# A change to a kernel

A Trainium2 kernel in Tile. Each change is traced through the code before it is run; then its result is given, and at the end why.

## The inputs

From the reference program:

~~~python
kernel_name = 'mk_conv_seq_d2_conv_nchw256_6d8f5b'
~~~

The reference program's inputs, by name, type and shape:

~~~text
x: float32 [4, 256, 64, 64]
L0_conv_wq: float32 [32, 256]
L0_conv_bq: float32 [32]
L0_conv_wk: float32 [32, 256]
L0_conv_bk: float32 [32]
L0_conv_wv: float32 [256, 256]
L0_conv_bv: float32 [256]
L0_conv_gamma: float32 [1]
L1_conv_gn1_w: float32 [256]
L1_conv_gn1_b: float32 [256]
L1_conv_f_w: float32 [96, 256]
L1_conv_f_b: float32 [96]
L1_conv_v_w: float32 [96, 256]
L1_conv_v_b: float32 [96]
L1_conv_proj_w: float32 [256, 96]
L1_conv_proj_b: float32 [256]
L1_conv_sim_alpha: float32 []
L1_conv_sim_beta: float32 []
L1_conv_ls1: float32 [256]
L1_conv_gn2_w: float32 [256]
L1_conv_gn2_b: float32 [256]
L1_conv_mlp_w1: float32 [1024, 256]
L1_conv_mlp_b1: float32 [1024]
L1_conv_mlp_w2: float32 [256, 1024]
L1_conv_mlp_b2: float32 [256]
L1_conv_ls2: float32 [256]
L1_conv_dw_w: float32 [256]
L1_conv_dw_g: float32 [256]
L1_conv_dw_b: float32 [256]
L1_conv_dw_m: float32 [256]
L1_conv_dw_v: float32 [256]
L1_conv_pw_w: float32 [256, 256]
L1_conv_pw_g: float32 [256]
L1_conv_pw_b: float32 [256]
L1_conv_pw_m: float32 [256]
L1_conv_pw_v: float32 [256]
~~~

## The kernel

This version passes the check below. Parts that the changes do not touch are left out, as marked.

~~~python
from contextlib import ExitStack
import concourse.bass as bass
import concourse.tile as tile
from concourse import mybir
from concourse.masks import make_identity
from concourse._compat import with_exitstack
F32 = mybir.dt.float32
AF = mybir.ActivationFunctionType
ALU = mybir.AluOpType
AX = mybir.AxisListType
P = 128
B, C, H, W = 4, 256, 64, 64
N = H * W
KC = C // P
NB = 512
NBLK = N // NB
XT = 1024
D = 32
HEADS, HD = 4, 24
ED = HEADS * HD
HID = 4 * C
GN_EPS = 1e-5
BN_EPS = 1e-3
L2_EPS = 1e-12
RG, GRP = 4, N // NB
LEAD, SLOTS = 10, 10
PC = [
# ... lines 28 to 30 left out
PV = {"b1": 0, "f_b": 8, "bq": 9, "bk": 10, "alpha": 11, "beta": 12, "gamma": 13}
NPV = 14
K_H4, K_H64, K_BD, K_POOL = 0, 4, 68, 164
NK = 676
# ... lines 35 to 52 left out
):
    nc = tc.nc
    PSUM = bass.MemoryType.PSUM
    const = ctx.enter_context(tc.tile_pool(name="const", bufs=1))
    big = ctx.enter_context(tc.tile_pool(name="big", bufs=1))
    spool = ctx.enter_context(tc.tile_pool(name="spool", bufs=N // XT + SLOTS))
    swap = ctx.enter_context(tc.tile_pool(name="swap", bufs=1))
    work = ctx.enter_context(tc.tile_pool(name="work", bufs=2))
    small = ctx.enter_context(tc.tile_pool(name="small", bufs=2))
    ps_s = ctx.enter_context(tc.tile_pool(name="ps_s", bufs=2, space=PSUM))
    ps_a = ctx.enter_context(tc.tile_pool(name="ps_a", bufs=1, space=PSUM))
    ps_m = ctx.enter_context(tc.tile_pool(name="ps_m", bufs=2, space=PSUM))
    dram = ctx.enter_context(tc.tile_pool(name="dram", bufs=2, space=bass.MemoryType.DRAM))
    def everywhere(dst, rows, name):
        d = dram.tile([NB], F32, tag="row", name=f"row_{name}")
        nc.sync.dma_start(out=d.rearrange("(a b) -> a b", b=D), in_=rows)
        nc.sync.dma_start(out=dst, in_=d.partition_broadcast(P))
    def load_x(b, t):
        xb = x[b].rearrange("(k p) h w -> p k (h w)", p=P)
        xt = spool.tile([P, KC, XT], F32, tag="s", name=f"x_{b}_{t}")
        for k in range(KC):
            nc.sync.dma_start(out=xt[:, k, :], in_=xb[:, k, t * XT : (t + 1) * XT])
        return xt
    def loaded(name, ap, shape):
        t = const.tile(shape, F32, name=name)
        nc.sync.dma_start(out=t, in_=ap)
        return t
    wqk_s = const.tile([P, KC, 2, D], F32, name="wqk_s")
# ... lines 81 to 83 left out
    bqk_s = const.tile([P, 2], F32, name="bqk_s")
# ... lines 85 to 90 left out
    gbv = const.tile([P, KC], F32, name="gbv")
# ... lines 92 to 95 left out
    pool_w = const.tile([P, 8, 32], F32, name="pool_w")
# ... lines 97 to 101 left out
    def load_mix(b):
        own_w["mix"] = swap.tile([P, KC, 2, 2 * ED + 32], F32, tag="mix", name=f"mix_{b}")
        for f in range(2):
            nc.sync.dma_start(
                out=own_w["mix"][:, :, f, 16 : 16 + 2 * ED],
                in_=wfv.rearrange("(k p) m -> p k m", p=P),
            )
    load_mix("first")
    fvb = const.tile([P, 2 * ED], F32, name="fvb")
    nc.sync.dma_start(out=fvb[:, ED:], in_=v_b.partition_broadcast(P))
    wproj_s = const.tile([ED + 1, C], F32, name="wproj_s")
# ... lines 113 to 116 left out
    ident = const.tile([P, P], F32, name="ident")
    make_identity(nc, ident)
    ones = const.tile([P, P], F32, name="ones")
    nc.gpsimd.memset(ones, 1.0)
    avg = const.tile([P, P], F32, name="avg")
    nc.gpsimd.memset(avg, 1.0 / P)
    left = const.tile([P, P], F32, name="left")
    nc.vector.tensor_tensor(left, ident, avg, ALU.subtract)
    rank = const.tile([P, 4], F32, name="rank")
    for m in range(4):
        nc.gpsimd.memset(rank[:, m : m + 1], 4.0 - m)
    def par(name, k=None):
        i = PC.index(name)
        return pc_s[:, :, i] if k is None else pc_s[:, k, i : i + 1]
    def pvc(name, p=P, off=0):
        i = PV[name] + off
        return pv_s[:p, i : i + 1]
    def rsqrt(dst, src, eps, meanwhile=lambda: None):
        nc.vector.tensor_scalar(dst, src, eps, None, ALU.add)
        nc.scalar.activation(dst, dst, AF.Sqrt)
        meanwhile()
        nc.vector.reciprocal(dst, dst)
    dw_d = const.tile([P, KC], F32, name="dw_d")
    dw_e = const.tile([P, KC], F32, name="dw_e")
    pw_s = const.tile([P, KC], F32, name="pw_s")
    pw_e = const.tile([P, KC], F32, name="pw_e")
    lsb1 = const.tile([P, KC], F32, name="lsb1")
    ab = const.tile([P, 2], F32, name="ab")
    wf_t = const.tile([ED, C], F32, name="wf_t")
    fb_w = pv_s[:ED, PV["f_b"] : PV["f_b"] + 1].to_broadcast([ED, P])
    def load_mlp(b):
        w1_s = own_w["w1"] = swap.tile([P, KC, HID], F32, tag="w1", name=f"w1_{b}")
        w2_s = own_w["w2"] = swap.tile([P, HID // P, C], F32, tag="w2", name=f"w2_{b}")
        nc.sync.dma_start(out=w1_s, in_=w1.rearrange("(k p) m -> p k m", p=P))
        nc.sync.dma_start(out=w2_s, in_=w2.rearrange("(k p) m -> p k m", p=P))
        own_w["q"] = [
            w1_s[:, k, h * HID // 2 : (h + 1) * HID // 2] for k in range(KC) for h in range(2)
        ]
    def turn_mlp():
        _, w_cd, _, w_d = own_w["q"]
        nc.gpsimd.tensor_tensor(w_cd, w_cd, w_d, ALU.add)
        nc.gpsimd.tensor_scalar(w_d, w_d, -1.0, None, ALU.mult)
    def derived():
# ... lines 160 to 168 left out
        nc.vector.tensor_tensor(lsb1, par("ls2"), par("mlp_b2"), ALU.mult)
# ... lines 170 to 173 left out
        tps = ps_m.tile([P, NB], F32, tag="m", name="wf_p")
# ... lines 175 to 181 left out
    gab = const.tile([P, 2 * KC], F32, name="gab")
    probe = const.tile([P, 1], F32, name="probe")
    nc.gpsimd.memset(probe, 1.0)
    def table(f):
        nc.scalar.activation(probe, probe, f)
    def group_norm(b, which, stats, fill, meanwhile=lambda: None):
        nm = f"{which}_{b}"
        mv = small.tile([P, 2], F32, tag="mv", name=f"mv_{nm}")
        nc.vector.bn_aggr(mv, stats.rearrange("p i s -> p (i s)"))
        ps1 = ps_a.tile([P, NB], F32, tag="a0", name=f"gnm_{nm}")
        nc.tensor.matmul(ps1[:, 0:1], left, mv[:, 0:1], start=True, stop=True)
        nc.tensor.matmul(ps1[:, 1:2], avg, mv[:, 0:1], start=True, stop=True)
        fill(1)
        dv = small.tile([P, 2], F32, tag="dv", name=f"dv_{nm}")
        nc.vector.tensor_copy(dv, ps1[:, 0:2])
        nc.vector.scalar_tensor_tensor(
            mv[:, 1:2], dv[:, 0:1], dv[:, 0:1], mv[:, 1:2], ALU.mult, ALU.add
        )
        nc.vector.tensor_scalar(dv[:, 1:2], dv[:, 1:2], -1.0, None, ALU.mult)
        ps2 = ps_a.tile([P, NB], F32, tag="a1", name=f"gnv_{nm}")
        nc.tensor.matmul(ps2[:, 0:1], avg, mv[:, 1:2], start=True, stop=True)
        rstd = small.tile([P, 1], F32, tag="rstd", name=f"rstd_{nm}")
        rsqrt(rstd, ps2[:, 0:1], GN_EPS, meanwhile)
        fill(3 if which == "gn1" else 1)
        if which == "gn2":
            table(AF.Gelu_apprx_tanh)
        ga = small.tile([P, KC], F32, tag="ga", name=f"ga_{nm}")
        gb = small.tile([P, KC], F32, tag="gb", name=f"gb_{nm}")
        nc.vector.tensor_scalar(ga, par(f"{which}_w"), rstd, None, ALU.mult)
        nc.vector.scalar_tensor_tensor(gb, ga, dv[:, 1:2], par(f"{which}_b"), ALU.mult, ALU.add)
        return ga, gb
    def block(tiles, k, nb):
        o = (nb % 2) * NB
        return tiles[nb // 2][:, k, o : o + NB]
    class Parts:
        pass
    def attention(b, xs):
        own = {}
        stats = small.tile([P, 2 * NBLK, 6], F32, tag="stats", name=f"st1_{b}")
        cells = small.tile([P, KC, NBLK, 4], F32, tag="cells", name=f"cells_{b}")
        qs, slots, mxs, accs, tops, rdens, ts = {}, {}, {}, {}, {}, {}, {}
        def k_half(i):
            if i == 0:
                own["k"] = big.tile([P, GRP, P], F32, tag="k", name=f"k_{b}")
            ps = ps_m.tile([P, 2, 2, P], F32, tag="m", name=f"kp_{b}_{i}")
# ... lines 227 to 243 left out
        def v_half(i):
            if i == 0:
                own["v"] = big.tile([P, N // P, C], F32, tag="v", name=f"v_{b}")
            if i % 2 == 0:
                vps[0] = ps_m.tile([P, 2, C], F32, tag="m", name=f"vp_{b}_{i // 2}")
# ... lines 249 to 259 left out
        def v_pair(i):
            v_half(2 * i)
            v_half(2 * i + 1)
        def q_four(i):
            ps = ps_m.tile([P, NB], F32, tag="m", name=f"qp_{b}_{i}")
# ... lines 265 to 273 left out
            own["q"] = work.tile([P, NB], F32, tag="q4", bufs=1, name=f"q4_{b}_{i}")
            nc.scalar.activation(own["q"], ps, AF.Identity, bias=bqk_s[:, 0:1])
        def q_block(nb, dma=nc.scalar):
            qs[nb] = work.tile([P, NB], F32, tag="q", name=f"q_{b}_{nb}")
            r = nb % 4
            for g in range(RG):
                dma.dma_start(
                    out=qs[nb][g * D : (g + 1) * D], in_=own["q"][r * D : (r + 1) * D]
                )
        def score(u, hooks=None, later=None):
            nb, g = divmod(u, GRP)
            q_s, k_s = qs[nb], own["k"]
            pool, tag = (swap, "w1") if u % (SLOTS + 1) == SLOTS else (spool, "s")
            s = slots[u] = pool.tile([P, RG, NB], F32, tag=tag, name=f"s_{b}_{u}")
            halves = [
                ps_s.tile([P, 2, NB], F32, tag="s", name=f"sc_{b}_{u}_{h}") for h in range(2)
            ]
            for r in range(RG):
                rows = slice(r * D, (r + 1) * D)
                nc.tensor.matmul(
                    halves[r // 2][:, r % 2, :], k_s[rows, g, :], q_s[rows, :], start=True, stop=True
                )
            if g == 0:
                tops[nb] = work.tile([P, 2, NB], F32, tag="top", bufs=1, name=f"top_{b}_{nb}")
            top = tops[nb]
            if hooks is not None:
                nc.scalar.copy(s[:, 0:2, :], halves[0])
                hooks.append(lambda: nc.scalar.copy(s[:, 2:4, :], halves[1]))
                for h in range(1 if g == 0 else 0, 2):
                    for i in range(2):
                        later.append(
                            lambda h=h, i=i: nc.vector.tensor_tensor(
                                top[:, i], s[:, i] if g == 0 else top[:, i], s[:, 2 * h + i], ALU.max
                            )
                        )
                return
            nc.scalar.copy(s[:, 0:2, :], halves[0])
            if g == 0:
                nc.vector.tensor_tensor(top, halves[1], s[:, 0:2, :], ALU.max)
            else:
                nc.vector.tensor_tensor(top, halves[1], top, ALU.max)
            nc.scalar.copy(s[:, 2:4, :], halves[1])
            if g:
                nc.vector.tensor_tensor(top, halves[0], top, ALU.max)
        def fold(nb):
            top = tops[nb]
            nc.vector.tensor_tensor(top[:, 0], top[:, 0], top[:, 1], ALU.max)
        def across(nb, tag="w2"):
            top = tops.pop(nb)
            tp = ps_m.tile([P, 4, P], F32, tag="m", name=f"tt_{b}_{nb}")
            for j in range(4):
                nc.tensor.transpose(tp[:, j, :], top[:, 0, j * P : (j + 1) * P], ident)
            mx = small.tile([P, 4], F32, tag="mx", name=f"mx_{b}_{nb}")
            nc.vector.tensor_reduce(mx, tp, AX.X, ALU.max)
            dg = work.tile([P, 4, P], F32, tag=tag, bufs=1, name=f"dg_{b}_{nb}")
            nc.vector.tensor_tensor(
                dg,
                ident.unsqueeze(1).to_broadcast([P, 4, P]),
                mx.unsqueeze(2).to_broadcast([P, 4, P]),
                ALU.mult,
            )
            return dg
        def spare():
            if "w2" not in own:
                own["w2"] = swap.tile([P, 7, P], F32, tag="w2", name=f"few_{b}")
                nc.gpsimd.memset(own["w2"][:, :3], 0.0)
            return own["w2"]
        def reduced(src, flipped, low, op):
            nc.vector.transpose(flipped, src)
# ... lines 343 to 346 left out
            for r in range(4):
                nc.vector.tensor_copy(four[:, r], low[r * D : (r + 1) * D, :16])
            one = low[:D, 3 * D : 4 * D]
            nc.vector.tensor_reduce(
                one[:, :16], low[:D, D : D + 64].rearrange("p (r c) -> p c r", r=4), AX.X, op
            )
            return one
        def rows(one, low, dst, name):
            nc.vector.transpose(low[:D, :D], one)
            everywhere(dst, low[:16, :D], name)
        def highest(nb):
            top = tops.pop(nb)
            low = spare()[:, nb % 2]
            one = reduced(top[:, 0], top[:, 1], low, ALU.max)
            mb = work.tile([P, NB], F32, tag="w2", bufs=1, name=f"mr_{b}_{nb}")
            rows(one, low, mb, f"mx_{b}_{nb}")
            return mb
        def known(nb, mb):
            mxs[nb] = ps_m.tile([P, NB], F32, tag="m", name=f"mb_{b}_{nb}")
            nc.scalar.copy(mxs[nb], mb)
        def spread(nb, dg):
            mxs[nb] = ps_m.tile([P, NB], F32, tag="m", name=f"mb_{b}_{nb}")
            nc.tensor.matmul(
                mxs[nb], ones, dg.rearrange("p j n -> p (j n)"), start=True, stop=True
            )
        def exps(u):
            nb, g = divmod(u, GRP)
            s = slots[u]
            if g == 0:
                accs[nb] = work.tile([P, 2, NB], F32, tag="acc", bufs=1, name=f"acc_{b}_{nb}")
            acc = accs[nb]
            for h in range(2):
                sh = s[:, 2 * h : 2 * h + 2, :]
                nc.vector.tensor_tensor(
                    sh, sh, mxs[nb].unsqueeze(1).to_broadcast([P, 2, NB]), ALU.subtract
                )
                nc.scalar.activation(sh, sh, AF.Exp)
            if g == 0:
                nc.gpsimd.tensor_tensor(acc, s[:, 0:2], s[:, 2:4], ALU.add)
            else:
                for h in range(2):
                    nc.gpsimd.tensor_tensor(acc, acc, s[:, 2 * h : 2 * h + 2], ALU.add)
        def weigh(u, av, quarter):
            g = u % GRP
            for c in range(KC):
                nc.tensor.matmul(
                    av[c],
                    own["v"][:, RG * g + quarter, c * P : (c + 1) * P],
                    slots[u][:, quarter, :],
                    start=(g == 0 and quarter == 0),
                    stop=(g == GRP - 1 and quarter == RG - 1),
                )
        def gather(nb):
            acc = accs.pop(nb)
            rdens[nb] = work.tile([P, NB], F32, tag="rden", bufs=1, name=f"rden_{b}_{nb}")
            nc.gpsimd.tensor_tensor(rdens[nb], acc[:, 0], acc[:, 1], ALU.add)
        def clear(nb, av):
            ts[nb] = work.tile([P, KC, NB], F32, tag="t", bufs=1, name=f"t_{b}_{nb}")
            nc.scalar.activation(ts[nb][:, 0], av[0], AF.Identity, scale=pvc("gamma"))
            nc.vector.tensor_scalar(ts[nb][:, 1], av[1], pvc("gamma"), None, ALU.mult)
        def total(nb):
            few = spare()
            low = few[:, 2]
            flipped = few[:, 3:].rearrange("p a n -> p (a n)")
            one = reduced(rdens[nb], flipped, low, ALU.add)
            nc.vector.reciprocal(one[:, :16], one[:, :16])
            rows(one, low, rdens[nb], f"rd_{b}_{nb}")
        def add(nb):
            t_s, rden = ts.pop(nb), rdens.pop(nb)
            nc.gpsimd.tensor_tensor(
                t_s, t_s, rden.unsqueeze(1).to_broadcast([P, KC, NB]), ALU.mult
            )
            o = (nb % 2) * NB
            yb = xs[nb // 2][:, :, o : o + NB]
            nc.gpsimd.tensor_tensor(yb, yb, t_s, ALU.add)
        def seen(nb):
            for c in range(KC):
                nc.vector.bn_stats(stats[:, 2 * nb + c, :], block(xs, c, nb))
        def pooled(nb):
            o = (nb % 2) * NB
            nc.vector.tensor_reduce(
                cells[:, :, nb, :],
                xs[nb // 2][:, :, o : o + NB].rearrange("p k (h a w) -> p k a h w", h=8, a=4),
                AX.XY,
                ALU.add,
            )
        units = NBLK * GRP
        half = {}
        def alone():
            k_half(0)
# ... lines 437 to 441 left out
            for u in range(GRP):
                if u == RG - 1:
                    k_half(1)
                hooks, maxima = [], []
                score(u, hooks, maxima)
                for f in hooks + maxima:
                    f()
                v_pair(u + 4)
            fold(0)
            for i in range(GRP + 4, GRP + 6):
                v_pair(i)
            half["dg"] = across(0)
            v_pair(GRP + 6)
            spread(0, half["dg"])
            v_pair(GRP + 7)
            exps(0)
            score(GRP)
        def maximum():
            half["dg"] = across(0, "rden")
        def first():
            spread(0, half["dg"])
        at = {(u, 0): u + LEAD for u in range(units - LEAD)}
        if b:
            for i in range(6):
                del at[i, 0]
            at.update({divmod((14 * i + 10) // 5, RG): GRP + i for i in range(8)})
        else:
            for i in range(6):
                del at[i, 0]
            at.update({divmod(3 * i + 2, RG): GRP + 1 + i for i in range(7)})
        def due(u, quarter):
            p = at.get((u, quarter))
            if p is not None:
                score(p)
                if p % GRP == GRP - 1:
                    fold(p // GRP)
        def weighting(ahead, fill, early):
            mb, av = None, None
            biased = {u: (i // KC, i % KC) for i, u in enumerate((3, 4, 5, 6, 20, 28, 36, 44))}
            for u in range(units):
                nb, g = divmod(u, GRP)
                more = nb + 1 < NBLK
                if g == 0:
                    av = [
                        ps_a.tile([P, NB], F32, tag=f"a{c}", name=f"av{c}_{b}_{nb}")
                        for c in range(KC)
                    ]
                if g + 1 < GRP:
                    exps(u + 1)
                else:
                    gather(nb)
                p = u + LEAD
# ... lines 494 to 499 left out
                if p - units > 1:
                    ahead()
                if g == GRP - 1 and more:
                    exps(u + 1)
                weigh(u, av, 0)
# ... lines 505 to 516 left out
                weigh(u, av, 2)
                if g == GRP - 2 and more:
                    known(nb + 1, mb)
                due(u, 3)
                if g == GRP - 3 and more:
                    mb = highest(nb + 1)
                weigh(u, av, 3)
                if u == 1:
                    early()
                if u in biased:
                    t, c = biased[u]
# ... lines 528 to 530 left out
                if u == 2 * GRP + 1:
                    q_four(1)
                if g == 3 and nb + 2 < NBLK:
                    q_block(nb + 2)
                if g == GRP - 1 and more:
                    clear(nb, av)
            nb = NBLK - 1
            table(AF.Sqrt)
            den = ps_m.tile([P, NB], F32, tag="m", name=f"den_{b}_{nb}")
# ... lines 540 to 548 left out
            t_s = work.tile([P, KC, NB], F32, tag="t", bufs=1, name=f"t_{b}_{nb}")
            rec = t_s[:, 1, :P]
            nc.vector.reciprocal(rec, den[:, :P])
            inv = ps_m.tile([P, NB], F32, tag="m", name=f"inv_{b}_{nb}")
            for j in range(4):
                nc.tensor.matmul(
                    inv[:, j * P : (j + 1) * P],
                    ident[:, j * D : j * D + 1].to_broadcast([P, P]),
                    rec,
                    start=True,
                    stop=True,
                )
            rden = rdens[nb]
            nc.scalar.copy(rden, inv)
            fill(6)
            for c in range(KC):
                yb = block(xs, c, nb)
                nc.vector.tensor_tensor(t_s[:, c], av[c], rden, ALU.mult)
                nc.vector.scalar_tensor_tensor(
                    yb, t_s[:, c], pvc("gamma"), yb, ALU.mult, ALU.add
                )
            seen(nb)
            return stats, cells, lambda: pooled(nb)
        parts = Parts()
        parts.xs, parts.alone, parts.weighting = xs, alone, weighting
        parts.score, parts.fold, parts.q_block = score, fold, q_block
        parts.maximum, parts.first, parts.exps = maximum, first, exps
        parts.projections = [lambda i=i: v_half(i) for i in range(N // P)]
        parts.projections[26:26] = [lambda: k_half(0), lambda: q_four(0), lambda: k_half(1)]
        return parts
    h64_q = h64[:ED].rearrange("p (q h m) -> p q h m", q=4, h=HEADS)
    def cluster(b, ys, stats, cells, rest, fill, gelu):
        pool = small.tile([P, KC, 4, 4], F32, tag="pool", bufs=1, name=f"pool_{b}")
        def pooling():
            rest()
            rows = cells.rearrange("p k (r two) a -> p k r two a", two=2)
            nc.vector.tensor_tensor(pool, rows[:, :, :, 0], rows[:, :, :, 1], ALU.add)
            nc.vector.tensor_scalar(pool, pool, 1.0 / 256, None, ALU.mult)
        ga, gb = group_norm(b, "gn1", stats, fill, pooling)
        xns, mix = {}, own_w["mix"]
        def norm(nb):
            xns[nb] = xn = work.tile(
                [P, KC, NB], F32, tag=("t", "acc")[nb % 2], bufs=1, name=f"xn1_{b}_{nb}"
            )
            for k in range(KC):
                dst = xn[:, k, :].rearrange("p (f h w) -> p f h w", f=2, h=8)
                src = block(ys, k, nb).rearrange("p (h f w) -> p f h w", h=8, f=2)
                a, s = ga[:, k : k + 1], gb[:, k : k + 1]
                if nb < 2 and k == 0:
                    nc.vector.tensor_scalar(dst, src, a, s, ALU.mult, ALU.add)
                else:
                    nc.scalar.activation(dst, src, AF.Identity, scale=a, bias=s)
        for k in range(KC):
# ... lines 602 to 604 left out
        pcen = ps_a.tile([P, NB], F32, tag="a0", name=f"pcen_{b}")
# ... lines 606 to 613 left out
        cen = small.tile([P, 2, 2, 2, 2], F32, tag="cen", bufs=1, name=f"cen_{b}")
# ... lines 615 to 623 left out
        scr = work.tile([P, 2 * NB], F32, tag="top", bufs=1, name=f"scr_{b}")
# ... lines 625 to 639 left out
        wc = ps_a.tile([P, 4, 64], F32, tag="a1", name=f"wc_{b}")
        lens = ps_a.tile([P, NB], F32, tag="a0", name=f"len_{b}")
# ... lines 642 to 656 left out
        dot_b = small.tile([P, 64], F32, tag="dotb", bufs=1, name=f"dotb_{b}")
# ... lines 658 to 660 left out
        vf = [
            spool.tile([P, 2, 4, 2 * ED], F32, tag="s", name=f"vf_{b}_{i}") for i in range(4)
        ]
        prns = [small.tile([P, 64], F32, tag="prn", name=f"prn_{b}_{f}") for f in range(2)]
        sgs = [
            work.tile([P, NB // 2], F32, tag=f"w{f}", bufs=1, name=f"sg_{b}_{f}") for f in range(2)
        ]
        sim = spool.tile([P, 8, 4, 32], F32, tag="s", name=f"sim_{b}")
        nc.gpsimd.memset(sim[:, :, :, 16:], 0.0)
        nc.gpsimd.memset(sim[:, :, :, 16:17], 1.0)
        def folded(t):
            return t.rearrange("p (q j s) -> p q j s", q=2, j=8)
        def quad(t):
            return t.rearrange("p (c m) -> p c m", m=4)
        def over_m(t):
            return t.unsqueeze(2).to_broadcast([P, 64, 4])
        def similar(f, meanwhile=lambda: None):
            sg = sgs[f]
            rsqrt(prns[f], prns[f], L2_EPS, meanwhile)
            table(AF.Gelu_apprx_tanh)
            nc.vector.tensor_tensor(quad(sg), quad(sg), over_m(prns[f]), ALU.mult)
            nc.scalar.activation(sg, sg, AF.Tanh, scale=ab[:, 0:1], bias=ab[:, 1:2])
            if f == 0:
                gelu(0)
                table(AF.Sqrt)
        def largest(f):
            sg, o, best = sgs[f], oh[:, f * 256 : (f + 1) * 256], bests[f]
            nc.vector.tensor_scalar(sg, sg, 0.5, 0.5, ALU.mult, ALU.add)
            nc.vector.tensor_reduce(best, quad(sg), AX.X, ALU.max)
            nc.vector.tensor_tensor(quad(o), quad(sg), over_m(best), ALU.is_equal)
            nc.vector.tensor_tensor(
                quad(o), quad(o), rank.unsqueeze(1).to_broadcast([P, 64, 4]), ALU.mult
            )
        def weights(f):
            sg, o, best = sgs[f], oh[:, f * 256 : (f + 1) * 256], bests[f]
            nc.vector.tensor_reduce(best, quad(o), AX.X, ALU.max)
            nc.vector.tensor_tensor(quad(o), quad(o), over_m(best), ALU.is_equal)
            own = slice(2 * f, 2 * f + 2)
            s = sim[:, :, own, :16].rearrange("p j q s -> p q j s")
            nc.vector.tensor_tensor(s, folded(sg), folded(o), ALU.mult)
        later = {6: lambda: similar(0), 7: lambda: (largest(0), weights(0))}
        def heads(nb):
            fh, o = nb // 4, nb % 4
            f = vf[nb // 2][:, nb % 2, :, :ED]
            (nc.gpsimd if nb < NBLK - 1 else nc.vector).tensor_tensor(f, f, f, ALU.mult)
            nc.vector.tensor_reduce(
                prns[fh].rearrange("p (q j h) -> p q j h", q=2, j=8)[:, :, 2 * o : 2 * o + 2],
                f.rearrange("p (g j) (h e) -> p g j h e", g=2, h=HEADS),
                AX.X,
                ALU.add,
            )
        for nb in range(NBLK):
# ... lines 713 to 718 left out
            ps = ps_s.tile([P, 2, 2, C], F32, tag="s", name=f"fv_{b}_{nb}")
# ... lines 720 to 746 left out
        agg_p = ps_a.tile([P, NB], F32, tag="a0", name=f"agg_{b}")
        def summed(w, first):
            for j in range(8):
                for q in range(4):
                    nc.tensor.matmul(
                        agg_p[q * 32 : (q + 1) * 32, :ED],
                        w(j, q),
                        vf[2 * (q // 2) + j // 4][:, (j // 2) % 2, 2 * (q % 2) + j % 2, ED:],
                        start=(first and j == 0),
                        stop=(not first and j == 7),
                    )
# ... lines 758 to 766 left out
        cnt_p = ps_a.tile([P, NB], F32, tag="a1", name=f"cnt_{b}")
# ... lines 768 to 781 left out
        sim_t = work.tile([P, 2, NB], F32, tag="t", bufs=1, name=f"simt_{b}")
        def turned(hb):
            tp = ps_s.tile([P, 2, NB], F32, tag="s", name=f"tp_{b}_{hb}")[:, 0, :]
            for j in range(4):
                nc.tensor.transpose(
                    tp[:, j * P : (j + 1) * P],
                    sim[:, 4 * hb + j].rearrange("p q s -> p (q s)"),
                    ident,
                )
            nc.scalar.copy(sim_t[:, hb], tp)
        turned(0)
        aggt = ps_a.tile([P, NB], F32, tag="a1", name=f"aggt_{b}")
# ... lines 794 to 803 left out
        gp = ps_a.tile([P, NB], F32, tag="a0", name=f"gp_{b}")
# ... lines 805 to 811 left out
        g_s = work.tile([P, C], F32, tag="acc", bufs=1, name=f"g_{b}")
        nc.scalar.copy(g_s, gp[:, :C])
        fill(1)
        stats2 = small.tile([P, 2 * NBLK, 6], F32, tag="stats", name=f"st2_{b}")
        pieces = {}
        def seen(hb, c):
            for q in range(4):
                nc.vector.bn_stats(stats2[:, 4 * q + 2 * hb + c, :], pieces[hb, c, q])
        def products(hb, c, qs):
            if c == 0:
                two = [
                    ps_s.tile([P, 2, NB], F32, tag="s", name=f"op_{b}_{hb}_{c}_{f}")
# ... lines 824 to 826 left out
            else:
                ops = {
                    q: ps_a.tile([P, NB], F32, tag=f"a{q % 2}", name=f"op_{b}_{hb}_{c}_{q}")
# ... lines 830 to 840 left out
            for q in qs:
                y = pieces[hb, c, q] = ys[2 * (q // 2) + hb][:, c, :].rearrange(
                    "p (h f w) -> p f h w", h=16, f=2
                )[:, q % 2]
                if c == 0:
                    nc.vector.scalar_tensor_tensor(
                        y,
                        ops[q].rearrange("p (h w) -> p h w", h=16),
                        par("ls1", c),
                        y,
                        ALU.mult,
                        ALU.add,
                    )
                else:
                    add = work.tile(
                        [P, NB], F32, tag=f"w{(4 * hb + q) % 3}", bufs=1, name=f"cl_{b}_{hb}_{q}"
                    )
                    nc.scalar.activation(add, ops[q], AF.Identity, scale=par("ls1", c))
                    nc.gpsimd.tensor_tensor(
                        y, add.rearrange("p (h w) -> p h w", h=16), y, ALU.add
# ... lines 861 to 874 left out
        fill(5)
        return stats2
    def late_block(b, y, gab):
        nb = NBLK - 1
        ob = out[b].rearrange("(k p) h w -> p k (h w)", p=P)
        held = {}
        def begin():
            held["x"] = spool.tile([P, 2, KC, NB], F32, tag="s", name=f"xl_{b}")
            held["y"] = spool.tile([P, 2, KC, NB], F32, tag="s", name=f"yl_{b}")
# ... lines 884 to 892 left out
            x = held["x"]
            nc.gpsimd.tensor_tensor(x[:, 1, 0], x[:, 0, 0], x[:, 0, 1], ALU.subtract)
        def hidden(j):
            return held["h", j // 4][:, j % 4]
        def first(j, k):
            if k == 0:
                if j % 4 == 0:
                    held["h", j // 4] = spool.tile([P, 4, NB], F32, tag="s", name=f"hl_{b}_{j}")
                held["p"] = ps_m.tile([P, NB], F32, tag="m", name=f"hlp_{b}_{j}")
            x = held["x"]
            nc.tensor.matmul(
                held["p"],
                own_w["w1"][:, k, j * P : (j + 1) * P],
                x[:, 1, 0] if k and j >= 4 else x[:, 0, k],
                start=(k == 0),
                stop=(k == KC - 1),
            )
            if k:
                nc.scalar.activation(hidden(j), held["p"], AF.Identity, bias=pvc("b1", P, j))
        def gelu(i):
            for j in range(4 * i, 4 * i + 4):
                nc.scalar.activation(hidden(j), hidden(j), AF.Gelu_apprx_tanh)
        def second(j, c):
            if j == 0:
                held["a", c] = ps_m.tile([P, NB], F32, tag="m", name=f"mol_{b}_{c}")
            nc.tensor.matmul(
                held["a", c],
                own_w["w2"][:, j, c * P : (c + 1) * P],
                hidden(j),
                start=(j == 0),
                stop=(j == HID // P - 1),
            )
            if j == HID // P - 1:
                t = work.tile([P, NB], F32, tag=f"w{c}", bufs=1, name=f"tl_{b}_{c}")
                nc.scalar.activation(t, held["a", c], AF.Identity, scale=par("ls2", c))
                nc.gpsimd.tensor_tensor(held["y"][:, 0, c], held["y"][:, 0, c], t, ALU.add)
                nc.scalar.activation(
                    held["x"][:, 1, c],
                    held["y"][:, 0, c],
                    AF.Relu,
                    scale=dw_d[:, c : c + 1],
                    bias=dw_e[:, c : c + 1],
                )
        def last(c, k):
            if k == 0:
                held["p"] = ps_m.tile([P, NB], F32, tag="m", name=f"pwl_{b}_{c}")
            x = held["x"]
            nc.tensor.matmul(
                held["p"],
                wpw_s[:, k, c * P : (c + 1) * P],
                x[:, 1, k],
                start=(k == 0),
                stop=(k == KC - 1),
            )
            if k:
                nc.scalar.activation(
                    x[:, 0, c],
                    held["p"],
                    AF.Relu,
                    scale=pw_s[:, c : c + 1],
                    bias=pw_e[:, c : c + 1],
                )
                nc.sync.dma_start(out=ob[:, c, nb * NB : (nb + 1) * NB], in_=x[:, 0, c])
        todo = [lambda j=j, k=k: first(j, k) for j in range(8) for k in range(KC)]
        todo += [lambda j=j, c=c: second(j, c) for j in range(8) for c in range(KC)]
        todo += [lambda: None]
        todo += [lambda c=c, k=k: last(c, k) for c in range(KC) for k in range(KC)]
        return begin, todo, gelu
    def mlp(b, ys, stats2, fill, nxt, blocks):
        W_A, W_CD, W_B, W_D = own_w["q"]
        w2_s = own_w["w2"]
        w_bcd, w_bac, w_abcd = (
            work.tile([P, HID // 2], F32, tag=f"w{i}", bufs=1, name=f"{n}_{b}")
            for i, n in enumerate(("w_bcd", "w_bac", "w_abcd"))
        )
        nc.gpsimd.tensor_tensor(w_abcd, W_CD, W_A, ALU.subtract)
        nc.gpsimd.tensor_tensor(w_bac, w_abcd, W_D, ALU.add)
        nc.gpsimd.tensor_tensor(w_bcd, W_B, w_abcd, ALU.subtract)
        ga, gb = group_norm(b, "gn2", stats2, fill)
        fill(N)
        ob = out[b].rearrange("(k p) h w -> p k (h w)", p=P)
        pairs = {}
        HB = NB // 2
        def norm(nb, eng):
            pairs[nb] = pr = spool.tile([P, 2, KC, NB], F32, tag="s", name=f"xn2_{b}_{nb}")
            def scaled(k):
                nc.vector.tensor_scalar(
                    pr[:, 0, k, :],
                    block(ys, k, nb),
                    ga[:, k : k + 1],
                    gb[:, k : k + 1],
                    ALU.mult,
                    ALU.add,
                )
            e, f, g, h = quarters(pr[:, 0])
            t2, t4, t3, _ = quarters(pr[:, 1])
            scaled(0)
            eng.tensor_tensor(f, f, e, ALU.subtract)
            scaled(1)
            eng.tensor_tensor(t2, h, f, ALU.subtract)
            eng.tensor_tensor(t3, e, t2, ALU.subtract)
            eng.tensor_tensor(t4, t2, g, ALU.subtract)
        def quarters(t):
            return t[:, 0, :HB], t[:, 0, HB:], t[:, 1, :HB], t[:, 1, HB:]
        def last(nb):
            zs = pairs.pop(nb)
            ps = ps_s.tile([P, 2, NB], F32, tag="s", name=f"pw_{b}_{nb}")
            for c in range(KC):
                for k in range(KC):
                    nc.tensor.matmul(
                        ps[:, c, :],
                        wpw_s[:, k, c * P : (c + 1) * P],
                        zs[:, 1, k, :],
                        start=(k == 0),
                        stop=(k == KC - 1),
                    )
            def out_c(c):
                o_s = zs[:, 0, c, :]
                nc.scalar.activation(
                    o_s, ps[:, c, :], AF.Relu, scale=pw_s[:, c : c + 1], bias=pw_e[:, c : c + 1]
                )
                nc.sync.dma_start(out=ob[:, c, nb * NB : (nb + 1) * NB], in_=o_s)
            for c in range(KC):
                hooks.append(lambda c=c: out_c(c))
        norm(0, nc.vector)
        if nxt:
            nxt.q_block(0, nc.sync)
            nxt.q_block(1, nc.sync)
        def product(out, w, j, x):
            nc.tensor.matmul(out, w[:, j * P : (j + 1) * P], x, start=True, stop=True)
        def second(nb, acc, hs, j):
            for i in range(2):
                jj = j + HID // P // 2 * i
                for c in range(KC):
                    yield nc.tensor.matmul(
                        acc[c],
                        w2_s[:, jj, c * P : (c + 1) * P],
                        hs[:, i],
                        start=(j == 0 and i == 0),
                        stop=(j == HID // P // 2 - 1 and i == 1),
                    )
        def first(nb, j, todo):
            e, f, g, h = quarters(pairs[nb][:, 0])
            t2, t4, t3, _ = quarters(pairs[nb][:, 1])
            hs = work.tile([P, 2, NB], F32, tag=("t", "acc")[j % 2], bufs=1, name=f"hs_{b}_{nb}_{j}")
            h1, h2, h3, h4 = quarters(hs)
            u = ps_m.tile([P, NB], F32, tag="m", name=f"hu_{b}_{nb}_{j}")[:, :HB]
            p = ps_m.tile([P, NB], F32, tag="m", name=f"hp_{b}_{nb}_{j}")[:, :HB]
            q = ps_s.tile([P, 2, NB], F32, tag="s", name=f"hq_{b}_{nb}_{j}")[:, 0, :HB]
            act = AF.Gelu_apprx_tanh
            lo, hi = pvc("b1", P, j), pvc("b1", P, j + 4)
            def gelu(dst, src, bias):
                nc.scalar.activation(dst, src, act, bias=bias)
            def mo(n):
                for _ in range(n):
                    next(todo, None)
            def plus(dst, ps, term):
                nc.vector.tensor_tensor(dst, ps, term, ALU.add)
            product(p, W_A, j, e)
            nc.scalar.copy(h1, p)
            product(u, w_abcd, j, t2)
            plus(h2, u, h1)
            hook()
            rest(2 if nb == blocks - 1 and j == 3 else 1)
            mo(1)
            product(q, W_CD, j, f)
            product(u, w_bac, j, t3)
            plus(h3, u, h2)
            product(p, W_B, j, g)
            plus(h4, q, h3)
            plus(h2, q, h2)
            gelu(h4, h4, hi)
            plus(h1, p, h1)
            gelu(h1, h1, lo)
            mo(1)
            product(u, W_D, j, t4)
            plus(h3, u, h3)
            gelu(h3, h3, hi)
            if nb == blocks - 1 and j == 3:
                rest(1)
            mo(1)
            product(q, w_bcd, j, h)
            plus(h2, q, h2)
            gelu(h2, h2, lo)
            rest(1)
            mo(1)
            return hs
        def finish(nb, acc):
            def relu(c):
                nc.scalar.activation(
                    pairs[nb][:, 1, c, :],
                    block(ys, c, nb),
                    AF.Relu,
                    scale=dw_d[:, c : c + 1],
                    bias=dw_e[:, c : c + 1],
                )
            for c in range(KC):
                yb = block(ys, c, nb)
                nc.vector.scalar_tensor_tensor(
                    yb, acc[c], par("ls2", c), yb, ALU.mult, ALU.add
                )
                hooks.append(lambda c=c: relu(c))
        hooks, maxima = [], []
        def hook():
            while hooks:
                hooks.pop(0)()
        def rest(n):
            for _ in range(min(n, len(maxima))):
                maxima.pop(0)()
        acc, todo = None, iter(())
        if blocks == NBLK:
            at = {(u, 2): u for u in range(GRP)}
        else:
            at = {(u, 2): u for u in range(5)} | {(5, 0): 5, (6, 1): 6, (6, 2): 7}
        for nb in range(blocks):
            for j in range(4):
                hs = first(nb, j, todo)
                if j == 0:
                    if nb:
                        finish(nb - 1, acc)
                    acc = [
                        ps_a.tile([P, NB], F32, tag=f"a{c}", name=f"mo{c}_{b}_{nb}")
                        for c in range(KC)
                    ]
                if nxt and (nb, j) in at:
                    nxt.score(at[nb, j], hooks, maxima)
                if j == 1:
                    if nb:
                        last(nb - 1)
                    if nb + 1 < blocks:
                        norm(nb + 1, nc.gpsimd)
                todo = second(nb, acc, hs, j)
        for _ in range(2):
            next(todo)
        if nxt:
            rest(len(maxima))
            nxt.fold(0)
            nxt.maximum()
        table(AF.Exp)
        for _ in todo:
            pass
        if nxt:
            nxt.first()
        finish(blocks - 1, acc)
        hook()
        if nxt:
            nxt.exps(0)
        last(blocks - 1)
        hook()
        if blocks < NBLK:
            y = []
            for k in range(KC):
                y.append(work.tile([P, NB], F32, tag=f"w{k}", bufs=1, name=f"y_{b}_{k}"))
                nc.gpsimd.tensor_copy(y[k], block(ys, k, NBLK - 1))
            nc.gpsimd.tensor_copy(gab[:, :KC], ga)
            nc.gpsimd.tensor_copy(gab[:, KC:], gb)
            return late_block(b, y, gab)
    def filler(todo):
        def fill(n):
            for _ in range(min(n, len(todo))):
                todo.pop(0)()
        return fill
    with tc.manual_schedule():
        here = attention(0, xs0)
        here.alone()
        late = None
        for b in range(B):
            xs1, begun = [], []
            nxt = attention(b + 1, xs1) if b + 1 < B else None
            def ahead():
                if nxt and len(xs1) < N // XT:
                    xs1.append(load_x(b + 1, len(xs1)))
                elif late and not begun:
                    begun.append(begin())
            begin, todo, gelu = late or (None, list(nxt.projections) if nxt else [], lambda i: None)
            fill = filler(todo)
            stats, cells, rest = here.weighting(ahead, fill, (lambda: None) if b else derived)
            stats2 = cluster(b, here.xs, stats, cells, rest, fill, gelu)
            late = mlp(b, here.xs, stats2, fill, nxt, NBLK - (b == B - 2))
            here = nxt
def _laid_out(i):
    import numpy as np
    f = np.float32
    def T(a):
        return np.ascontiguousarray(np.asarray(a).T)
    l0 = {k[len("L0_conv_") :]: np.asarray(v) for k, v in i.items() if k.startswith("L0_conv_")}
    l1 = {k[len("L1_conv_") :]: np.asarray(v) for k, v in i.items() if k.startswith("L1_conv_")}
    wqk = np.zeros((C, 2, P), f)
    pv = np.zeros((P, NPV), f)
    for r in (0, 64):
# ... lines 1183 to 1186 left out
        pv[r + D, PV["bk"]] = 1.0
    pv[:, 0:8] = l1["mlp_b1"].reshape(HID // P, P).T
    pv[:ED, PV["f_b"]] = l1["f_b"]
    pv[:, PV["alpha"]] = l1["sim_alpha"]
# ... lines 1191 to 1193 left out
    head = np.arange(ED) // HD
    h4 = (head[:, None] == np.arange(HEADS)[None, :]).astype(f)
    cst[:ED, K_H4 : K_H4 + HEADS] = h4
    cst[:ED, K_H64 : K_H64 + 64] = np.tile(np.repeat(h4, 4, axis=1), (1, 4))
    cst[:ED, K_BD : K_BD + ED] = head[:, None] == head[None, :]
    pw = (np.arange(P) % 32) // 16
    ph = (np.arange(32) % 8) // 4
    m = 2 * ph[None, :] + pw[:, None]
    pool = (m[:, :, None, None] == np.arange(4)) / f(256)
    cst[:, K_POOL : K_POOL + NB] = np.broadcast_to(pool, (P, 32, HEADS, 4)).reshape(P, NB)
    return {
        "x": np.ascontiguousarray(i["x"]),
        "wqk": wqk,
# ... lines 1207 to 1209 left out
        "w1": T(l1["mlp_w1"]),
        "w2": T(l1["mlp_w2"]),
        "wpw": T(l1["pw_w"]),
        "pc": np.stack([l1[n] for n in PC], axis=1),
# ... lines 1214 to 1218 left out
def kernel(**inputs):
    import concourse.bacc as _bacc
    from concourse.bass_utils import run_bass_kernel_spmd as _run
    nc = _bacc.Bacc("TRN2", target_bir_lowering=False, num_devices=1)
    arrays, args = {}, []
    for name, a in _laid_out(inputs).items():
        arrays[f"in_{name}"] = a
        args.append(
            nc.dram_tensor(f"in_{name}", a.shape, mybir.dt.from_np(a.dtype), kind="ExternalInput").ap()
        )
    args.append(nc.dram_tensor("out_0", (B, C, H, W), F32, kind="ExternalOutput").ap())
    with tile.TileContext(nc) as tc:
        attention_then_cluster_block(tc, *args)
    r = _run(nc, [arrays], core_ids=[0])
    return r.results[0]["out_0"]
~~~

## The check

Each version is built for the chip and then run in the instruction-level simulator with its race detector on. The run must end, and the outputs must be finite and agree with the reference within bounds. A version can fail by a data race, a semaphore race, a deadlock, NaN or inf, wrong values, a read of memory that it has not written, or a refusal by the build. The simulator fills memory that was never written with NaN and refuses most reads of bytes that still belong to an earlier tile. Tile gives a tile its slot at its first write; tiles of one tag take their slots in the order in which the code first writes them, while other ready work may be reordered; a deadlock over slots is found when the kernel is built.

## Change 1, to the kernel above

~~~diff
--- before.py
+++ after.py
@@ -457,7 +457,7 @@
             exps(0)
             score(GRP)
         def maximum():
-            half["dg"] = across(0, "rden")
+            half["dg"] = across(0, "t")
         def first():
             spread(0, half["dg"])
         at = {(u, 0): u + LEAD for u in range(units - LEAD)}
@@ -968,8 +968,18 @@
         nc.gpsimd.tensor_tensor(w_abcd, W_CD, W_A, ALU.subtract)
         nc.gpsimd.tensor_tensor(w_bac, w_abcd, W_D, ALU.add)
         nc.gpsimd.tensor_tensor(w_bcd, W_B, w_abcd, ALU.subtract)
+        h_n = HID // P // 2
+        some = swap.tile([P, 2 * h_n, P], F32, tag="mix", name=f"w2s_{b}")
+        s2_s, w3_s = some[:, :h_n], some[:, h_n:]
+        w7_s = work.tile([P, h_n, P], F32, tag="rden", bufs=1, name=f"w2d_{b}")
+        a11_s, a12_s = w2_s[:, :h_n, :P], w2_s[:, h_n:, :P]
+        a21_s, a22_s = w2_s[:, :h_n, P:], w2_s[:, h_n:, P:]
+        nc.gpsimd.tensor_tensor(w7_s, a21_s, a11_s, ALU.subtract)
         ga, gb = group_norm(b, "gn2", stats2, fill)
         fill(N)
+        nc.gpsimd.tensor_tensor(a21_s, a21_s, a22_s, ALU.subtract)
+        nc.gpsimd.tensor_tensor(s2_s, a21_s, a11_s, ALU.subtract)
+        nc.gpsimd.tensor_tensor(w3_s, s2_s, a12_s, ALU.add)
         ob = out[b].rearrange("(k p) h w -> p k (h w)", p=P)
         pairs = {}
         HB = NB // 2
@@ -1021,61 +1031,97 @@
         def product(out, w, j, x):
             nc.tensor.matmul(out, w[:, j * P : (j + 1) * P], x, start=True, stop=True)
         def second(nb, acc, hs, j):
-            for i in range(2):
+            for i, c in ((0, 0), (1, 0), (1, 1), (0, 1)):
                 jj = j + HID // P // 2 * i
-                for c in range(KC):
-                    yield nc.tensor.matmul(
-                        acc[c],
-                        w2_s[:, jj, c * P : (c + 1) * P],
-                        hs[:, i],
-                        start=(j == 0 and i == 0),
-                        stop=(j == HID // P // 2 - 1 and i == 1),
-                    )
+                yield nc.tensor.matmul(
+                    acc[c],
+                    w2_s[:, jj, c * P : (c + 1) * P],
+                    hs[:, i],
+                    start=(j == 0 and i == c),
+                    stop=(j == HID // P // 2 - 1 and i != c),
+                )
+        def second_by_seven(nb, acc, hs, j):
+            h1, h2, h3, h4 = quarters(hs)
+            one, end = j == 0, j == h_n - 1
+            x, y, z, w = acc
+            def q(bank, half, a, t, start=False, stop=False):
+                return nc.tensor.matmul(
+                    bank[:, half * HB : (half + 1) * HB], a[:, j], t, start=start, stop=stop
+                )
+            yield q(x, 0, a12_s, h3, one)
+            yield q(x, 1, w3_s, h4, stop=end)
+            nc.gpsimd.tensor_tensor(h4, h2, h4, ALU.add)
+            nc.gpsimd.tensor_tensor(h2, h2, h1, ALU.subtract)
+            yield q(y, 0, a11_s, h1, one, end)
+            nc.gpsimd.tensor_tensor(h1, h1, h4, ALU.subtract)
+            nc.gpsimd.tensor_tensor(h3, h1, h3, ALU.add)
+            if end:
+                early(nb, acc)
+            yield q(z, 0, w7_s, h4, one)
+            yield q(z, 1, a21_s, h2, stop=end)
+            yield q(w, 0, s2_s, h1, one)
+            yield q(w, 1, a22_s, h3, stop=end)
+        def early(nb, acc):
+            yb = block(ys, 0, nb)
+            nc.scalar.copy(quarters(pairs[nb][:, 1])[0], acc[1][:, :HB])
+            nc.vector.scalar_tensor_tensor(yb, acc[0], par("ls2", 0), yb, ALU.mult, ALU.add)
         def first(nb, j, todo):
             e, f, g, h = quarters(pairs[nb][:, 0])
             t2, t4, t3, _ = quarters(pairs[nb][:, 1])
             hs = work.tile([P, 2, NB], F32, tag=("t", "acc")[j % 2], bufs=1, name=f"hs_{b}_{nb}_{j}")
             h1, h2, h3, h4 = quarters(hs)
-            u = ps_m.tile([P, NB], F32, tag="m", name=f"hu_{b}_{nb}_{j}")[:, :HB]
-            p = ps_m.tile([P, NB], F32, tag="m", name=f"hp_{b}_{nb}_{j}")[:, :HB]
-            q = ps_s.tile([P, 2, NB], F32, tag="s", name=f"hq_{b}_{nb}_{j}")[:, 0, :HB]
+            ps = ps_s.tile([P, 2, NB], F32, tag="s", name=f"hp_{b}_{nb}_{j}")
+            p, u = ps[:, 0, :HB], ps[:, 1, :HB]
             act = AF.Gelu_apprx_tanh
             lo, hi = pvc("b1", P, j), pvc("b1", P, j + 4)
             def gelu(dst, src, bias):
                 nc.scalar.activation(dst, src, act, bias=bias)
-            def mo(n):
-                for _ in range(n):
+            todo, slots = todo
+            slots = list(slots)
+            def mo():
+                for _ in range(slots.pop(0)):
                     next(todo, None)
             def plus(dst, ps, term):
                 nc.vector.tensor_tensor(dst, ps, term, ALU.add)
+                if drips:
+                    drips.pop(0)()
+            mo()
             product(p, W_A, j, e)
             nc.scalar.copy(h1, p)
             product(u, w_abcd, j, t2)
             plus(h2, u, h1)
             hook()
             rest(2 if nb == blocks - 1 and j == 3 else 1)
-            mo(1)
+            mo()
+            ps = ps_s.tile([P, 2, NB], F32, tag="s", name=f"hq_{b}_{nb}_{j}")
+            q, u = ps[:, 0, :HB], ps[:, 1, :HB]
             product(q, W_CD, j, f)
             product(u, w_bac, j, t3)
             plus(h3, u, h2)
+            ps = ps_s.tile([P, 2, NB], F32, tag="s", name=f"hr_{b}_{nb}_{j}")
+            p, u = ps[:, 0, :HB], ps[:, 1, :HB]
             product(p, W_B, j, g)
             plus(h4, q, h3)
             plus(h2, q, h2)
             gelu(h4, h4, hi)
             plus(h1, p, h1)
             gelu(h1, h1, lo)
-            mo(1)
+            mo()
             product(u, W_D, j, t4)
             plus(h3, u, h3)
             gelu(h3, h3, hi)
+            if j == 1:
+                hook()
             if nb == blocks - 1 and j == 3:
                 rest(1)
-            mo(1)
+            mo()
+            q = ps_s.tile([P, 2, NB], F32, tag="s", name=f"ht_{b}_{nb}_{j}")[:, 0, :HB]
             product(q, w_bcd, j, h)
             plus(h2, q, h2)
             gelu(h2, h2, lo)
             rest(1)
-            mo(1)
+            mo()
+            next(todo, None)
             return hs
         def finish(nb, acc):
             def relu(c):
@@ -1086,20 +1132,47 @@
                     scale=dw_d[:, c : c + 1],
                     bias=dw_e[:, c : c + 1],
                 )
+            if len(acc) == KC:
+                for c in range(KC):
+                    yb = block(ys, c, nb)
+                    nc.vector.scalar_tensor_tensor(
+                        yb, acc[c], par("ls2", c), yb, ALU.mult, ALU.add
+                    )
+                    hooks.append(lambda c=c: relu(c))
+                return
+            _, _, z, w = acc
+            p7, p5, p6, p4 = (t[:, i * HB : (i + 1) * HB] for t in (z, w) for i in range(2))
+            own = pairs[nb][:, 1]
+            d1, d2, d3, d4 = quarters(own)
+            y0, y1 = block(ys, 0, nb), block(ys, 1, nb)
+            y3, y4 = y1[:, :HB], y1[:, HB:]
+            def sum_(dst, ps, term):
+                nc.vector.tensor_tensor(dst, ps, term, ALU.add)
+            def scaled(y, term, c):
+                nc.vector.scalar_tensor_tensor(y, term, par("ls2", c), y, ALU.mult, ALU.add)
+            sum_(d4, p6, d1)
+            sum_(d3, p7, d4)
+            scaled(y3, p4, 1)
+            drips.append(lambda: sum_(d2, p5, d4))
+            drips.append(lambda: scaled(y4, p5, 1))
+            drips.append(lambda: scaled(y0, own[:, 0], 0))
+            drips.append(
+                lambda: scaled(
+                    y1.rearrange("p (x n) -> p x n", x=2),
+                    d3.unsqueeze(1).to_broadcast([P, 2, HB]),
+                    1,
+                )
+            )
             for c in range(KC):
-                yb = block(ys, c, nb)
-                nc.vector.scalar_tensor_tensor(
-                    yb, acc[c], par("ls2", c), yb, ALU.mult, ALU.add
-                )
-                hooks.append(lambda c=c: relu(c))
-        hooks, maxima = [], []
+                drips.append(lambda c=c: hooks.append(lambda: relu(c)))
+        hooks, maxima, drips = [], [], []
         def hook():
             while hooks:
                 hooks.pop(0)()
         def rest(n):
             for _ in range(min(n, len(maxima))):
                 maxima.pop(0)()
-        acc, todo = None, iter(())
+        acc, todo = None, (iter(()), (0,) * 5)
         if blocks == NBLK:
             at = {(u, 2): u for u in range(GRP)}
         else:
@@ -1114,14 +1187,36 @@
                         ps_a.tile([P, NB], F32, tag=f"a{c}", name=f"mo{c}_{b}_{nb}")
                         for c in range(KC)
                     ]
-                if nxt and (nb, j) in at:
+                    if nb < blocks - 1:
+                        acc += [
+                            ps_m.tile([P, NB], F32, tag="m", name=f"mo{c}_{b}_{nb}")
+                            for c in range(2, 4)
+                        ]
+                    else:
+                        nc.sync.dma_start(
+                            out=a21_s,
+                            in_=w2.rearrange("(k p) m -> p k m", p=P)[:, :h_n, P:],
+                        )
+                scored = nxt and (nb, j) in at
+                if scored:
                     nxt.score(at[nb, j], hooks, maxima)
                 if j == 1:
+                    assert not drips
+                    if scored:
+                        hook()
                     if nb:
                         last(nb - 1)
                     if nb + 1 < blocks:
                         norm(nb + 1, nc.gpsimd)
-                todo = second(nb, acc, hs, j)
+                if len(acc) == KC:
+                    todo = second(nb, acc, hs, j), (0, 1, 1, 1, 1)
+                else:
+                    todo = second_by_seven(nb, acc, hs, j), (
+                        (2, 2, 1, 1, 1) if scored else (0, 2, 2, 1, 2)
+                    )
+        todo = todo[0]
+        for _ in range(2):
+            next(todo)
         for _ in range(2):
             next(todo)
         if nxt:
~~~

### Trace

1. Hunks in order.
- `maximum`: the `dg` tile moves from work tag `rden` to `t` (4 KiB slot, one buffer).
- `mlp` head: `some` in swap tag `mix` ([P,8,128], 4096 B), `w7_s` in work tag `rden` (2048 B), four views of `w2_s`, and four GpSimd ops, one of them in place on `a21_s`.
- `second`: new order of its four matmuls, with new start/stop.
- `second_by_seven` and `early`: seven products into four banks (`a0`, `a1`, two `m`), with in-place GpSimd ops on `hs`.
- `first`: its PSUM moves from `m` to four `ps_s` tiles; `mo` takes counts from a tuple; `plus` pops `drips`; one extra `hook()`.
- `finish`: a path for four accumulators.
- Main loop: `acc` of length 4 except in the last block, a DMA restoring `a21_s`, and an assert.
- Tail: four `next` calls.

2. Is the algebra right? With h1..h4 as the quarters, the code forms h4'=h2+h4, h2'=h2-h1, h1'=h1-h2-h4 and h3'=h1'+h3. The weights are w7=a21-a11, S1=a21-a22, s2=S1-a11 and w3=s2+a12. This is Winograd's form with A12, A22 and the lower half of h negated. So P2=a12·h3, P3=w3·h4, P1=a11·h1, P7=w7·h4', P5=S1·h2', P6=s2·h1' and p4=a22·h3'. The outputs must be C11=P1+P2, C12=P1+P6+P5+P3, C21=P1+P6+P7+p4 and C22=P1+P6+P7+P5.

3. Does `finish` form those? `early` adds P2|P3 to y0 and saves P1 in d1. Then d4=P6+d1, d3=P7+d4 and d2=P5+d4. y0 receives d1|d2, y3 receives p4, y4 receives p5, and both halves of y1 receive d3. All four agree; the unpacking `p7, p5, p6, p4` matches z0, z1, w0, w1.

4. Written bits. In x, z and w only half 0 at j=0 has `start`; half 1 follows on the in-order PE without it. The Trainium skill (PSUM page) states that the start clears the whole bank's bits over the written quadrants, so half 1 overwrites disjoint columns at j=0 and adds afterwards. No half 0 is restarted later. The missing `stop` on half 0 has no effect on the hardware by the same page. In `second`, c=1 comes first at i=1, where `i == c` gives the start; each c ends where `i != c`. These flags hold.

5. Yields against slots. `second_by_seven` yields 7; (2,2,1,1,1) and (0,2,2,1,2) both sum to 7, and `mo()` is called five times. The final `next(todo, None)` only ends the generator. `second` yields 4: (0,1,1,1,1), or the four `next` calls at the tail. The empty iterator has slots of 0. Counts close.

6. In-place writes on `hs`. h4 is rewritten after x1 reads it, h1 after y, h3 after x0; each rewrite is issued after its reader, so Tile orders it. `early` overwrites t2 of `pairs[nb]` when j=3's products run inside `first(nb+1,0)`; its last reader `product(u, w_abcd, j, t2)` was in `first(nb,3)`. Closed.

7. Drips. `finish(nb-1)` queues six. `first(nb,1)` calls `plus` seven times, the sixth being `plus(h3, u, h3)` just before `if j == 1: hook()`. Thus both relu hooks are queued by then and run, after d1..d4 have been consumed, and before `last(nb-1)` pops the pair. The assert holds.

8. Can the two `m` slots deadlock? z and w of a block hold both. `finish` reads all of w (p6, p4) immediately; drips 1 and 2 read p5 from z. Ordinary trip: z0 of the new block is issued in the third `mo`, after five drips. Suspicious trip: blocks = 7, nb = 5, where (5,0) is scored, so the counts are 2,2,1,1,1. There the second `mo` issues y and z0 after only drip 1, while drip 2 still has to read the old z, behind a `plus` that needs a later PE product. If the new z required the old z's slot, PE would wait on itself. The old w, however, has been fully read by lines issued in `finish`, and Tile allocates from the free pool, so the new z takes the old w's slot. w0 comes in the fourth `mo`, after six drips, when the old z is free. No cycle.

9. Other users of `m`. `fill(N)` empties the late block's and projections' work before the loop. `score` uses `ps_s`. In the last block `acc` holds only `a0` and `a1`, and drips drain in `first(6 or 7, 1)`, before `maximum` and `spread`. Closed.

10. `ps_s`, two slots: hr replaces hp after its copy and `plus(h2,u,h1)`; ht replaces hq after `plus(h2, q, h2)`; the next hp replaces hr. After `score`, half 0 is copied at once and half 1 by `hook()` before hq is written. At (6,1), `if scored: hook()` frees both before `last`. `out_c` runs from the hook before hq. No circular wait appears.

11. Weights. `a21_s` changes only after `fill(N)`, so the late block's `second`, which reads `own_w["w2"]`, gets raw data; the earlier `w7_s` write touches no original. The last block needs raw a21: the DMA follows `first(blocks-1,0)`, which issued the last S1 product, and precedes `second`'s reads. Its shapes are [P,4,128] on both sides.

12. Tag `t` for `dg`: the last `t` holder is hs of j=2, whose products were issued in `first(·,3)`. `spread` reads `dg` before the next attention writes `t`. `rden` is free after weighting on the printed lines.

13. Tag `mix`: `cluster` takes `own_w["mix"]`, and `some` is written in `mlp`. Calls of `load_mix(b)` after the first stand in left-out lines. A reload between the last use and `mlp` would collide with `some`; no printed line shows one. The slot grows from 3584 to 4096 B; the const total cannot be formed.

14. Every new GpSimd operand is in SBUF; PSUM is read by VectorE and ScalarE only, with one PSUM input per vector op. No operand is illegal.

15. The riskiest access is z0 at (5,0), closed by `finish` reading p6 and p4 immediately and thereby freeing a slot. The remaining risk is the unseen `mix` reload and space. The forecast is that the version passes.

Verdict before the run: it passes the check (chance of passing: 71 in 100).

### Result

The version passed the check.

## Why change 1 passed

A near version deadlocked:

~~~text
DeadlockException: Deadlock detected!
Tile hp_2_6_2_11948 (needed by I-11949, InstMatmult from kernel.py::1032) is waiting for a slot of tag 's' of pool 'ps_s' (bufs=2); all of that tag's slots are held by pw_2_5_11942, sc_3_6_1_11936.
If the tiles on a line above must be live at the same time, raise bufs= for their tag or give some of them another tag.
  line 1323, in kernel: with tile.TileContext(nc) as tc:
~~~

From that version to this one:

~~~diff
--- before.py
+++ after.py
@@ -1203,4 +1203,6 @@
                 if j == 1:
                     assert not drips
+                    if scored:
+                        hook()
                     if nb:
                         last(nb - 1)
~~~

The tight place is tag `s` of `ps_s`, which has two slots. `nxt.score` writes two `halves`: the first is copied at once, while the copy of `halves[1]` is only queued by `hooks.append`. At (6, 1) the score precedes `last(5)`, so `pw` takes the slot of the first half, and its `out_c` copies are queued too. The next `first(6, 2)` writes `hp` through `product(p, W_A, j, e)` before its own `hook()`. All three need a slot at once.

`if scored: hook()` copies `halves[1]` before `last`. `pw` and `hp` then take the two slots, and the `hook()` after `plus(h2, u, h1)` releases `pw` before `hq` is written.

Without that line, the near version's message shows `hp_2_6_2` waiting while `pw_2_5` and `sc_3_6_1` hold both slots; both releases come later, behind that matmul. The rule, slots given at first write with `bufs=2`, comes from the message and the check's text. The kernel before the change had `p` and `u` in `ps_m` and first wrote `q` after `hook()`, which protected it.

On a chip. No chip run of this version is shown, and a pass in the simulator leaves that open.

The trace in hindsight. Step 10 decided it: it names (6, 1) and `if scored: hook()`, but in one sentence and without running the case where the line is missing. Its "frees both before `last`" is false: the hook copies `halves[1]` only, since `score` itself copies `halves[0]`. Step 15 is false in "The riskiest access is z0 at (5,0)": the near version's run puts the tight spot at `hp_2_6_2` on `ps_s`. Step 1 is false in "its PSUM moves from `m`": only `p` and `u` moved, `q` was already in `ps_s`. The pass settles the doubts of step 13 on space and the `mix` reload, which rested on left-out lines.

To carry over. When a matmul output moves into a two-slot PSUM tag ahead of the call that runs queued copies, count, at each point where scores and other tiles of that tag coincide, which slots are released only by copies still in the queue.
